# A change to a kernel

A Trainium2 kernel in Tile. Each change is traced through the code before it is run; then its result is given, and at the end why.

## The inputs

From the reference program:

~~~python
kernel_name = 'mk_macaron_d1_jaxref_r8_867f2d'
_drawn_inputs = setup_inputs
def setup_inputs(seed: int=0):
    np.random.seed(seed)
    _w = jnp.asarray
    def _L0_attn_setup():
        import jax, jax.numpy as jnp
        import numpy as np
        B, L, D = (2, 256, 128)
        H, HD = (16, 64)
        LD = 32
        key = jax.random.key(seed)
        ks = jax.random.split(key, 6)
        s = lambda fan_in: 1.0 / np.sqrt(fan_in)
        x_bld = jax.random.normal(ks[0], (B, L, D), dtype=jnp.float32)
        Wq = jax.random.normal(ks[1], (D, H, HD), dtype=jnp.float32) * s(D)
        Wkv_down = jax.random.normal(ks[2], (D, LD), dtype=jnp.float32) * s(D)
        Wk_up = jax.random.normal(ks[3], (LD, H, HD), dtype=jnp.float32) * s(LD)
        Wv_up = jax.random.normal(ks[4], (LD, H, HD), dtype=jnp.float32) * s(LD)
        Wout = jax.random.normal(ks[5], (H, HD, D), dtype=jnp.float32) * s(H * HD)
        return {'x_bld': x_bld, 'Wq': Wq, 'Wkv_down': Wkv_down, 'Wk_up': Wk_up, 'Wv_up': Wv_up, 'Wout': Wout}
    _L0_attn_in = _L0_attn_setup()
    def _L0_ffn_setup():
        import jax, jax.numpy as jnp
        import numpy as np
        INT4_QMAX = 7.0
        def simulate_quantize_int4(w):
            scale = jnp.max(jnp.abs(w)) / INT4_QMAX
            q = jnp.clip(jnp.round(w / scale), -8.0, 7.0)
            return q * scale
        key = jax.random.key(seed)
        k_x, k_w, k_bias, k_a, k_b = jax.random.split(key, 5)
        d_in, features, rank = (128, 128, 16)
        x = jax.random.normal(k_x, (4, 1024, d_in), dtype=jnp.float32)
        kernel = jax.random.normal(k_w, (d_in, features), dtype=jnp.float32)
        bias = jax.random.normal(k_bias, (features,), dtype=jnp.float32)
        a = jax.random.normal(k_a, (d_in, rank), dtype=jnp.float32) * (1.0 / np.sqrt(d_in))
        b = jax.random.normal(k_b, (rank, features), dtype=jnp.float32) * 0.01
        return {'x': x, 'kernel': kernel, 'bias': bias, 'a': a, 'b': b}
    _L0_ffn_in = _L0_ffn_setup()
    _d = {'L0_attn_x_bld': _L0_attn_in['x_bld'], 'L0_attn_Wq': _L0_attn_in['Wq'], 'L0_attn_Wkv_down': _L0_attn_in['Wkv_down'], 'L0_attn_Wk_up': _L0_attn_in['Wk_up'], 'L0_attn_Wv_up': _L0_attn_in['Wv_up'], 'L0_attn_Wout': _L0_attn_in['Wout'], 'L0_ffn_kernel': _L0_ffn_in['kernel'], 'L0_ffn_bias': _L0_ffn_in['bias'], 'L0_ffn_a': _L0_ffn_in['a'], 'L0_ffn_b': _L0_ffn_in['b']}
    _x0 = _d['L0_attn_x_bld']
    _d['L0_attn_x_bld'] = jax.random.normal(jax.random.fold_in(jax.random.key(seed), 1), (16, 512, 128), dtype=_x0.dtype)
    del _x0
    return _d
def setup_inputs(seed=0):
    import zlib
    import numpy as np
    out = dict(_drawn_inputs(seed))
    spreads = {}
    factors = {'L0_ffn_a': 8.0, 'L0_ffn_b': 8.0}
    for name, (base, spread) in spreads.items():
        noise = np.random.default_rng([zlib.crc32(name.encode()), seed]).standard_normal(out[name].shape)
        drawn = base * np.exp(spread * noise) if base else spread * noise
        out[name] = jnp.asarray(drawn.astype(out[name].dtype))
    for name, factor in factors.items():
        out[name] = (out[name] * factor).astype(out[name].dtype)
    return out
~~~

## The kernel

This version passes the check below.

~~~python
from contextlib import ExitStack
import concourse.bass as bass
import concourse.tile as tile
from concourse import bass_isa, mybir
from concourse.bass import ts
from concourse.masks import make_causal_mask, make_identity
from concourse._compat import with_exitstack
F32 = mybir.dt.float32
BF16 = mybir.dt.bfloat16
AF = mybir.ActivationFunctionType
ALU = mybir.AluOpType
AX = mybir.AxisListType
PSUM = bass.MemoryType.PSUM
P = 128
EPS = 1e-5
MASK = -1e30
ROUND = 12582912.0
@with_exitstack
def macaron_kernel(
    ctx: ExitStack,
    tc: tile.TileContext,
    x: bass.AP,
    wq_t: bass.AP,
    wkv: bass.AP,
    wk_t: bass.AP,
    wv_t: bass.AP,
    wout: bass.AP,
    ffn_w: bass.AP,
    ffn_bias: bass.AP,
    ffn_a_t: bass.AP,
    ffn_b: bass.AP,
    out: bass.AP,
):
    nc = tc.nc
    B, L, D = x.shape
    LD = wkv.shape[1]
    R = ffn_b.shape[0]
    HD = 64
    H = wq_t.shape[0] // HD
    NT = L // P
    NW = H * HD // P
    HG = P // LD
    NG = H // HG
    assert D == P and NT * P == L and L <= 512 and HG == 4 and H % HG == 0
    scale = HD**-0.5
    assert scale == 0.125
    const = ctx.enter_context(tc.tile_pool(name="const", bufs=1))
    small = ctx.enter_context(tc.tile_pool(name="small", bufs=6))
    io = ctx.enter_context(tc.tile_pool(name="io", bufs=3))
    act2 = ctx.enter_context(tc.tile_pool(name="act2", bufs=2))
    probs = ctx.enter_context(tc.tile_pool(name="probs", bufs=2))
    dram = ctx.enter_context(tc.tile_pool(name="dram", bufs=4, space=bass.MemoryType.DRAM))
    ps_s = ctx.enter_context(tc.tile_pool(name="ps_s", bufs=2, space=PSUM))
    ps_t = ctx.enter_context(tc.tile_pool(name="ps_t", bufs=1, space=PSUM))
    ps_o = ctx.enter_context(tc.tile_pool(name="ps_o", bufs=1, space=PSUM))
    ps_m = ctx.enter_context(tc.tile_pool(name="ps_m", bufs=1, space=PSUM))
    ctx.enter_context(tc.manual_schedule())
    nc.scalar.preload_act_table_set("natural_log_exp_and_others")
    def load_x(b):
        x_sb = io.tile([P, NT, D], F32, tag="x", name=f"x_{b}")
        nc.sync.dma_start(x_sb, x[b].rearrange("(t p) d -> p t d", p=P))
        return x_sb
    xs = {0: load_x(0)}
    w_sb = const.tile([P, D], F32, tag="w_sb", name="w_sb")
    nc.scalar.dma_start(w_sb, ffn_w)
    a_sb = const.tile([R, D], F32, tag="a_sb", name="a_sb")
    nc.scalar.dma_start(a_sb, ffn_a_t)
    b_sb = const.tile([R, D], F32, tag="b_sb", name="b_sb")
    nc.scalar.dma_start(b_sb, ffn_b)
    bias_sb = const.tile([P, D], F32, tag="bias_sb", name="bias_sb")
    nc.scalar.dma_start(bias_sb, ffn_bias.partition_broadcast(P))
    wkv_sb = const.tile([P, LD], F32, tag="wkv_sb", name="wkv_sb")
    nc.scalar.dma_start(wkv_sb, wkv)
    def load_heads(src, n, name):
        t = const.tile([P, NW, n], F32, tag=name, name=name)
        nc.sync.dma_start(t, src.rearrange("(t p) n -> p t n", p=P))
        return t
    wq_sb = load_heads(wq_t, D, "wq_sb")
    wk_sb = load_heads(wk_t, LD, "wk_sb")
    xs[1] = load_x(1)
    wv_sb = load_heads(wv_t, LD, "wv_sb")
    wo_sb = load_heads(wout, D, "wo_sb")
    ident = const.tile([P, P], F32, tag="ident", name="ident")
    make_identity(nc, ident)
    ones_b = const.tile([P, P], BF16, tag="ones_b", name="ones_b")
    nc.vector.memset(ones_b, 1.0)
    ones_f = const.tile([P, P], F32, tag="ones_f", name="ones_f")
    nc.vector.memset(ones_f, 1.0)
    terms = []
    for k in range(2):
        t3 = const.tile([P, NT, P], BF16, tag=f"terms{k}", name=f"terms{k}")
        nc.vector.memset(t3, 0.0)
        terms.append(t3)
    ident_b = const.tile([P, P], BF16, tag="ident_b", name="ident_b")
    nc.vector.tensor_copy(ident_b, ident)
    eye_b = const.tile([P, LD], BF16, tag="eye_b", name="eye_b")
    for h in range(HG):
        rows = slice(h * LD, (h + 1) * LD)
        nc.vector.tensor_copy(eye_b[rows, :], ident[rows, ts(h, LD)])
    eye2_b = const.tile([P, 2, LD], BF16, tag="eye2_b", name="eye2_b")
    for k in range(2):
        nc.vector.tensor_copy(eye2_b[:, k, :], eye_b)
    mask_w = const.tile([P, NT, P], BF16, tag="mask_w", name="mask_w")
    nc.gpsimd.memset(mask_w, 0.0)
    def masks():
        for h in range(HG):
            rows = slice(h * LD, (h + 1) * LD)
            nc.gpsimd.affine_select(
                mask_w[rows, :, :], mask_w[rows, :, :], pattern=[[-LD, NT], [1, P]],
                compare_op=ALU.is_ge, fill=MASK, base=0, channel_multiplier=-1,
            )
    idle = ps_o.tile([P, 512], F32, tag="o", name="idle")
    def keep_clock(n):
        for _ in range(n):
            nc.tensor.matmul(idle[:, :P], lhsT=ident, rhs=ident, start=True, stop=True)
    def split(v, n, name):
        c = const.tile([P, n], F32, tag=f"{name}_c", name=f"{name}_c")
        hi = const.tile([P, n], F32, tag=f"{name}_hi", name=f"{name}_hi")
        lo = const.tile([P, n], F32, tag=f"{name}_lo", name=f"{name}_lo")
        nc.vector.tensor_scalar(c, v, 4097.0, None, ALU.mult)
        nc.vector.tensor_tensor(hi, c, v, ALU.subtract)
        nc.vector.tensor_tensor(hi, c, hi, ALU.subtract)
        nc.vector.tensor_tensor(lo, v, hi, ALU.subtract)
        return hi, lo
    def divisor(den, name):
        rden = const.tile([P, 1], F32, tag=f"{name}_r", name=f"{name}_r")
        nc.vector.reciprocal(rden, den)
        nden = const.tile([P, 1], F32, tag=f"{name}_n", name=f"{name}_n")
        nc.vector.tensor_scalar(nden, den, -1.0, None, ALU.mult)
        return (rden, *split(nden, 1, f"{name}_sd"))
    def divide(num, den, n, name):
        rden, d_hi, d_lo = den
        q = const.tile([P, n], F32, tag=f"{name}_q", name=f"{name}_q")
        nc.vector.tensor_scalar(q, num, rden, None, ALU.mult)
        q_hi, q_lo = split(q, n, f"{name}_sq")
        rest = const.tile([P, n], F32, tag=f"{name}_e", name=f"{name}_e")
        nc.vector.scalar_tensor_tensor(rest, q_hi, d_hi, num, ALU.mult, ALU.add)
        nc.vector.scalar_tensor_tensor(rest, q_hi, d_lo, rest, ALU.mult, ALU.add)
        nc.vector.scalar_tensor_tensor(rest, q_lo, d_hi, rest, ALU.mult, ALU.add)
        nc.vector.scalar_tensor_tensor(rest, q_lo, d_lo, rest, ALU.mult, ALU.add)
        nc.vector.scalar_tensor_tensor(q, rest, rden, q, ALU.mult, ALU.add)
        return q
    seven = const.tile([P, 1], F32, tag="seven", name="seven")
    nc.vector.memset(seven, 7.0)
    seven = divisor(seven, "qs")
    w_eff = const.tile([P, D], F32, tag="w_eff", name="w_eff")
    def largest_weight():
        wmax = const.tile([P, 1], F32, tag="wmax", name="wmax")
        nc.vector.tensor_reduce(wmax, w_sb, AX.X, ALU.max, apply_absolute_value=True)
        tp = ps_m.tile([P, 512], F32, tag="m", name="wmax_t")
        nc.tensor.transpose(tp[:1, :P], wmax, ident)
        top = const.tile([1, 1], F32, tag="wtop", name="wtop")
        nc.vector.tensor_reduce(top, tp[:1, :P], AX.X, ALU.max)
        row = const.tile([1, P], F32, tag="wrow", name="wrow")
        nc.vector.tensor_scalar(row, ones_f[:1, :], top, None, ALU.mult)
        tp = ps_m.tile([P, 512], F32, tag="m", name="wrow_t")
        nc.tensor.transpose(tp[:, :1], row, ident[:1, :1])
        wmax_all = const.tile([P, 1], F32, tag="wmax_all", name="wmax_all")
        nc.vector.tensor_copy(wmax_all, tp[:, :1])
        return wmax_all
    def quantised(qscale, ab):
        quant = divide(w_sb, divisor(qscale, "qw"), D, "qw")
        nc.vector.tensor_scalar(quant, quant, ROUND, -ROUND, ALU.add, ALU.add)
        nc.vector.tensor_scalar(quant, quant, 7.0, -8.0, ALU.min, ALU.max)
        nc.vector.tensor_scalar(quant, quant, qscale, None, ALU.mult)
        nc.vector.tensor_tensor(w_eff, ab[:, :D], quant, ALU.add)
        nc.vector.tensor_scalar(w_eff, w_eff, 0.5, None, ALU.mult)
    wqk = const.tile([P, NW, 2, LD], F32, tag="wqk", name="wqk")
    wqk_flat = wqk.rearrange("p t r c -> p (t r c)")
    wqk_ps = ps_s.tile([P, 2, 512], F32, tag="sx", name="wqk_ps")
    def query_weights():
        for t in range(NW):
            for r in range(2):
                rows = slice(r * HD, (r + 1) * HD)
                nc.tensor.matmul(
                    wqk_ps[:, r, ts(t, LD)], lhsT=wq_sb[rows, t, :], rhs=wk_sb[rows, t, :],
                    start=True, stop=True,
                )
    def query_weights_out():
        for r in range(2):
            nc.vector.tensor_scalar(
                wqk[:, :, r, :],
                wqk_ps[:, r, : NW * LD].rearrange("p (t c) -> p t c", c=LD),
                scale, None, ALU.mult,
            )
    wvo = const.tile([P, NG, D], F32, tag="wvo", name="wvo")
    def value_weights():
        for r in range(2):
            rows = slice(r * HD, (r + 1) * HD)
            acc = ps_m.tile([P, 512], F32, tag="m", name=f"wvo_ps{r}")
            for g in range(NG):
                for j in range(r, HG, 2):
                    nc.tensor.matmul(
                        acc[ts(j, LD), ts(g, D)], lhsT=wv_sb[rows, (g * HG + j) // 2, :],
                        rhs=wo_sb[rows, (g * HG + j) // 2, :], start=True, stop=True,
                    )
            for j in range(r, HG, 2):
                nc.vector.tensor_copy(
                    wvo[ts(j, LD), :, :], acc[ts(j, LD), : NG * D].rearrange("p (g d) -> p g d", d=D)
                )
            yield
    wkv4 = const.tile([P, HG, LD], F32, tag="wkv4", name="wkv4")
    wkv4_flat = wkv4.rearrange("p j c -> p (j c)")
    def latent_weights():
        for j in range(HG):
            nc.vector.tensor_copy(wkv4[:, j, :], wkv_sb)
    bias_bc = bias_sb.unsqueeze(1).to_broadcast([P, NT, D])
    def ln_stats(src, name, st, blocks):
        if "stats" not in st:
            st["stats"] = small.tile([P, NT, nc.vector.BN_STATS_DIM], F32, tag="stats", name=f"st_{name}")
            st["mv"] = small.tile([P, NT, 2], F32, tag="mv", name=f"mv_{name}")
        for t in blocks:
            nc.vector.bn_stats(st["stats"][:, t, :], src[:, t, :])
        for t in blocks:
            nc.vector.bn_aggr(st["mv"][:, t, :], st["stats"][:, t, :])
        if blocks[-1] == NT - 1:
            st["v"] = small.tile([P, NT], F32, tag="v", name=f"v_{name}")
            nc.vector.tensor_scalar(st["v"], st["mv"][:, :, 1], EPS, 1.0, ALU.add, ALU.mult)
    def ln_rstd(name, st):
        y = st["y"] = small.tile([P, NT], F32, tag="y", name=f"y_{name}")
        nc.scalar.activation(y, st["v"], AF.Ln)
        nc.scalar.activation(y, y, AF.Exp, scale=-0.5)
    def ln_apply(src, name, st):
        v, y = st["v"], st["y"]
        e = small.tile([P, NT], F32, tag="e", name=f"e_{name}")
        nc.vector.tensor_tensor(e, y, y, ALU.mult)
        nc.vector.tensor_tensor(e, e, v, ALU.mult)
        nc.vector.tensor_scalar(e, e, -0.5, 1.5, ALU.mult, ALU.add)
        nc.vector.tensor_tensor(y, y, e, ALU.mult)
        xn = st["xn"] = act2.tile([P, NT, D], F32, tag="xn", name=f"xn_{name}")
        for t in range(NT):
            nc.vector.tensor_scalar(
                xn[:, t, :], src[:, t, :], st["mv"][:, t, 0:1], st["y"][:, t : t + 1],
                ALU.subtract, ALU.mult,
            )
    def ln_turn(name, st, tag):
        tp = ps_m.tile([P, 512], F32, tag="m", name=f"tp_{name}")
        for t in range(NT):
            nc.tensor.transpose(tp[:, ts(t, P)], st["xn"][:, t, :], ident)
        xnt = st["t"] = act2.tile([P, L], F32, tag=tag, name=f"{tag}_{name}")
        nc.scalar.copy(xnt, tp[:, :L])
    def with_bias(src, name, engine):
        xb = act2.tile([P, NT, D], F32, tag="xb", name=f"xb_{name}")
        engine.tensor_tensor(xb, src, bias_bc, ALU.add)
        return xb
    def product(dst, w, mv, start=True, stop=True):
        for h in range(HG):
            nc.tensor.matmul(
                dst[ts(h, LD), :], lhsT=w[:, ts(h, LD)], rhs=mv, start=start, stop=stop, skip_group_check=True
            )
    def ffn(xnt, xb, name, tag, bufs):
        fp = ps_m.tile([P, NT, D], F32, tag="m", name=f"fp_{name}")
        for t in range(NT):
            product(fp[:, t, :], xnt[:, ts(t, P)], w_eff)
        dst = io.tile([P, NT, D], F32, tag=tag, name=f"{tag}_{name}", bufs=bufs)
        nc.vector.tensor_tensor(dst, fp, xb, ALU.add)
        return dst
    def front(b, st):
        x_sb = xs.pop(b)
        if b + 2 < B:
            xs[b + 2] = load_x(b + 2)
        na, nb = f"a{b}", f"b{b}"
        a, c = {}, {}
        ln_stats(x_sb, na, a, (0, 1))
        yield
        ln_stats(x_sb, na, a, (2, 3))
        yield
        if b:
            xb = with_bias(x_sb, na, nc.gpsimd)
            yield
        ln_rstd(na, a)
        yield
        ln_apply(x_sb, na, a)
        yield
        ln_turn(na, a, "xnt")
        yield
        if not b:
            xb = with_bias(x_sb, na, nc.vector)
            yield
        x1 = st["x1"] = ffn(a["t"], xb, na, "x1", 6)
        yield
        ln_stats(x1, nb, c, (0, 1))
        yield
        ln_stats(x1, nb, c, (2, 3))
        yield
        ln_rstd(nb, c)
        yield
        ln_apply(x1, nb, c)
        yield
        ln_turn(nb, c, "xnt_b")
        xnt = c["t"]
        yield
        mp = ps_m.tile([P, 512], F32, tag="m", name=f"kt_ps_{b}")
        product(mp[:, :L], wkv4_flat, xnt)
        kt = st["kt"] = act2.tile([P, L], F32, tag="kt", name=f"kt_{b}", bufs=3)
        nc.vector.tensor_copy(kt, mp[:, :L])
        yield
        qt = st["qt"] = act2.tile([P, NG, L], F32, tag="qt", name=f"qt_{b}", bufs=3)
        def query(g, mp):
            product(mp, wqk_flat[:, ts(g, P)], xnt)
            nc.scalar.copy(qt[:, g, :], mp)
        if b:
            query(0, ps_m.tile([P, L], F32, tag="m", name=f"qt_ps_{b}_0"))
        else:
            query(0, ps_t.tile([P, 2, 512], F32, tag="tx", name=f"qt_ps_{b}_0")[:, 0, :])
        yield
        query(1, ps_m.tile([P, L], F32, tag="m", name=f"qt_ps_{b}_1"))
        yield
        mp = ps_m.tile([P, NT, LD], F32, tag="m", name=f"lat_ps_{b}")
        for t in range(NT):
            product(mp[:, t, :], xnt[:, ts(t, P)], wkv_sb)
        lat = st["lat"] = act2.tile([P, NT, LD], F32, tag="lat", name=f"lat_{b}", bufs=3)
        nc.vector.tensor_copy(lat, mp)
        yield
        for g in range(2, NG):
            query(g, ps_m.tile([P, L], F32, tag="m", name=f"qt_ps_{b}_{g}"))
            yield
    FRONT_STEPS = (-4, -3, -3, -2, 0.5, 1, 4, 5, 6, 6, 7.5, 9, 13, 14, 16, 17, 20, 23)
    FIRST_STEPS = (1, 2, 7, 9)
    SECOND_STEPS = (0, 0, 0, 1, 2.5, 3, 4, 5, 6, 6, 7.5, 8, 13, 14, 16, 17, 20, 23)
    TAIL_STEPS = (5, 6, 7, 9, 10, 11, 12, 13.5, 15, 17, 19)
    LAST_STEPS = (2, 3, 4, 4, 5, 5, 6, 6.5, 8, 8, 9)
    def tail(b, st):
        x2 = io.tile([P, NT, D], F32, tag="x2", name=f"x2_{b}")
        c, nm = {}, f"c{b}"
        for t in range(NT):
            yp = ps_m.tile([P, D], F32, tag="m", name=f"yp_{b}_{t}")
            for g in range(NG):
                product(yp, st["ot"][:, g, ts(t, P)], wvo[:, g, :], g == 0, g == NG - 1)
            nc.vector.tensor_tensor(x2[:, t, :], yp, st["x1"][:, t, :], ALU.add)
            yield
            if t == 2:
                ln_stats(x2, nm, c, (0, 1))
                yield
        ln_stats(x2, nm, c, (2, 3))
        yield
        ln_rstd(nm, c)
        yield
        ln_apply(x2, nm, c)
        yield
        ln_turn(nm, c, "xnt_c")
        yield
        xb = with_bias(x2, nm, nc.gpsimd if b < B - 2 else nc.vector)
        yield
        x3 = ffn(c["t"], xb, nm, "x3", 3)
        nc.sync.dma_start(out[b].rearrange("(t p) d -> p t d", p=P), x3)
        yield
    STEP = [(k, u, p) for u, k in ((0, 0), (0, 1), (0, 2), (1, 0), (1, 1)) for p in (0, 1)]
    T_BLOCKS = (((0, 0, 512, 0),), ((3, 384, 128, 0), (1, 128, 384, P)))
    def s_parts(sc, st, g, kind, u, pair):
        small_, large = [], []
        diag = (sc[:, :, 384:].unsqueeze(2), sc[:, :, 256:].rearrange("p k (d n) -> p k d n", d=2),
                sc.rearrange("p k (u n) -> p k u n", u=2)[:, :, :, P:])[kind]
        for s in range(NT):
            for k in range(2):
                rows = ts(2 * pair + k, LD)
                small_.append((diag[:, k, :, ts(s, LD)], mask_w[rows, s, :],
                               eye2_b[rows, : diag.shape[2], :], s == 0, False))
        for i, v, col in (((3, u, 0),), ((2, u, 0), (0, u, 384)), ((1, 0, 0), (1, 1, 256)))[kind]:
            n = (i + 1) * P
            for k in range(2):
                rows = ts(2 * pair + k, LD)
                large.append((sc[:, k, col : col + n], st["qt"][rows, g + v, ts(i, P)], st["kt"][rows, :n],
                              False, True))
        return small_, large
    def t_parts(sc, st, g, kind, u, pair):
        small_, large = [], []
        for k in range(2):
            h = 2 * pair + k
            rows = ts(h, LD)
            bank = sc[:, k, :]
            if kind < 2:
                for n_, (j, q0, n, col) in enumerate(T_BLOCKS[kind]):
                    small_.append((bank[:, col : col + n], ones_b[h * LD : h * LD + 3, :],
                                   st["rows", g + u][h * LD : h * LD + 3, q0 : q0 + n], n_ == 0, False))
                    large.append((bank[:, col : col + n], st["kt"][rows, ts(j, P)],
                                  st["qt"][rows, g + u, q0 : q0 + n], False, True))
            else:
                both = bank.rearrange("p (b u n) -> p u b n", b=2, u=2)
                for v in range(2):
                    small_.append((both[:, v], ones_b[h * LD : h * LD + 3, :],
                                   st["rows", g + v][h * LD : h * LD + 3, 256:].rearrange("p (b n) -> p b n", b=2),
                                   v == 0, False))
                large.append((both, st["kt"][rows, ts(2, P)],
                              st["qt"][rows, g : g + 2, 256:].rearrange("p u (b n) -> p u b n", b=2), False, True))
        half = len(small_) // 2
        small_ = [x for two in zip(small_[:half], small_[half:]) for x in two]
        half = len(large) // 2
        return small_, [x for two in zip(large[:half], large[half:]) for x in two]
    def probabilities(st, g, kind):
        if ("pt", kind, g) not in st:
            st["pt", kind, g] = probs.tile(
                [P, 2, 4, 2, P], F32, tag=f"pt{kind}", name=f"pt{kind}_{st['b']}_{g}", bufs=1 if kind == 2 else 2
            )
        return st["pt", kind, g]
    def burst(s_at, t_at, r):
        kind, u, pair = STEP[r]
        lists = []
        if t_at:
            st, g = t_at
            pool, tag = (ps_s, "sx") if r % 2 and not s_at else (ps_t, "tx")
            tx = pool.tile([P, 2, 512], F32, tag=tag, name=f"tx_{st['b']}_{g}_{r}")
            lists.append(t_parts(tx, st, g, kind, u, pair))
        if s_at:
            st, g = s_at
            sx = ps_s.tile([P, 2, 512], F32, tag="sx", name=f"sx_{st['b']}_{g}_{r}")
            lists.append(s_parts(sx, st, g, kind, u, 1 - pair))
        for size in range(2):
            seqs = [x[size] for x in lists]
            for i in range(0, max(map(len, seqs), default=0), 2):
                for seq in seqs:
                    for dst, w, mv, first, last in seq[i : i + 2]:
                        nc.tensor.matmul(dst, lhsT=w, rhs=mv, start=first, stop=last, skip_group_check=True)
        if s_at:
            st, g = s_at
            if ("nmax", g) not in st:
                st["nmax", g] = small.tile([P, 2, NT, HG], F32, tag="nmax", name=f"nmax_{st['b']}_{g}")
            nmax = st["nmax", g]
            heads = ts(1 - pair, 2)
            if kind < 2:
                for i, col in (((3, 0),), ((2, 0), (0, 384)))[kind]:
                    nc.vector.tensor_reduce(
                        nmax[:, u, i, heads], sx[:, :, col : col + (i + 1) * P], AX.X, ALU.max, negate=True
                    )
            else:
                nc.vector.tensor_reduce(
                    nmax[:, :, 1, heads], sx.rearrange("p k (u n) -> p u k n", u=2), AX.X, ALU.max, negate=True
                )
        if t_at:
            st, g = t_at
            pt = probabilities(st, g + (u if kind < 2 else 0), kind)[:, pair]
            nc.scalar.activation(
                pt.rearrange("p b k n -> p k b n"), tx.rearrange("p k (b n) -> p k b n", n=P), AF.Exp
            )
            diag = pt[:, : (1 if kind == 0 else 2)].rearrange("p b k n -> p (b k) n")
            nc.gpsimd.affine_select(
                diag, diag, pattern=[[0, diag.shape[1]], [1, P]], compare_op=ALU.is_ge,
                fill=0.0, base=0, channel_multiplier=-1,
            )
    def maxima(st, g, u):
        t3 = terms[u].rearrange("p i (h c) -> p i h c", c=LD)
        left = st["nmax", g][:, u]
        for k in range(3):
            nc.gpsimd.tensor_copy(t3[:, :, :, k], left)
            if k < 2:
                rest = small.tile([P, NT, HG], F32, tag=f"rest{k}", name=f"rest{k}_{st['b']}_{g + u}")
                nc.gpsimd.tensor_tensor(rest, left, t3[:, :, :, k], ALU.subtract)
                left = rest
    def maxima_t(st, g, u):
        tp = ps_m.tile([P, NT, P], F32, tag="m", name=f"mt_{st['b']}_{g + u}")
        for i in range(NT):
            product(tp[:, i, :], terms[u][:, i, :], ident_b)
        rows = st["rows", g + u] = act2.tile([P, L], BF16, tag="rows", name=f"rows_{st['b']}_{g + u}", bufs=4)
        nc.vector.tensor_copy(rows, tp.rearrange("p i q -> p (i q)"))
    def add_01(st, g, pair):
        if pair == 0:
            st["b01", g] = probs.tile([P, 2, 3, 2, P], F32, tag="b01", name=f"b01_{st['b']}_{g}")
        nc.gpsimd.tensor_tensor(
            st["b01", g][:, pair], st["pt", 0, g][:, pair, 1:], st["pt", 1, g][:, pair, 1:], ALU.add
        )
    def add_23(st, g, u):
        both = st["b23", g + u] = probs.tile([P, 2, 2, P], F32, tag="b23", name=f"b23_{st['b']}_{g + u}", bufs=1)
        nc.gpsimd.tensor_tensor(both, st["pt", 2, g][:, :, 2 + u], st["pt", 1, g + u][:, :, 0], ALU.add)
    PIECES = {"0a": ((0, 0, 2, 0, 0),), "0b": ((0, 2, 4, 0, 256),), "1a": ((1, 1, 3, 1, 128),),
              "1b": ((1, 3, 4, 1, 384), (1, 0, 1, 3, 384)), "2": ((2, 0, 4, 2, 256),)}
    def pieces(st, g, u, which):
        for kind, lo, hi, j, q in PIECES[which]:
            if kind < 2:
                tile_ = st["pt", kind, g + u][:, :, lo:hi]
            else:
                tile_ = st["pt", 2, g].rearrange("p r (b u) k n -> p r u b k n", u=2)[:, :, u]
            yield [tile_[:, h // 2, :, h % 2, :] for h in range(HG)], j, q, P * tile_.shape[2]
    def values(st, g, u, *parts):
        if parts[0] == "0a":
            st["o_ps", u] = ps_o.tile([P, 512], F32, tag="o", name=f"o_{st['b']}_{g + u}")
        o_ps = st["o_ps", u]
        for which in parts:
            for heads, j, q, n in pieces(st, g, u, which):
                for h in range(HG):
                    nc.tensor.matmul(
                        o_ps[ts(h, LD), q : q + n].rearrange("p (b n) -> p b n", n=P),
                        lhsT=st["lat"][:, j, :], rhs=heads[h],
                        start=which == "0a", stop=True, skip_group_check=True,
                    )
        if parts[-1] == "2":
            st["osb", g + u] = act2.tile([P, L], F32, tag="osb", name=f"osb_{st['b']}_{g + u}", bufs=4)
            nc.scalar.copy(st["osb", g + u], o_ps)
    def sums(st, g, u):
        b, g1 = st["b"], g + u
        s_ps = ps_o.tile([P, 512], F32, tag="o", name=f"s_{b}_{g1}")
        tiles = ((st["pt", 0, g1][:, :, :1], 0), (st["b01", g1], P), (st["pt", 2, g][:, :, u : u + 1], 256),
                 (st["b23", g1].unsqueeze(2), 384))
        for n_, (tile_, q) in enumerate(tiles):
            for h in range(HG):
                nc.tensor.matmul(
                    s_ps[ts(h, LD), q : q + P * tile_.shape[2]].rearrange("p (b n) -> p b n", n=P),
                    lhsT=ones_f[:, :LD], rhs=tile_[:, h // 2, :, h % 2, :],
                    start=n_ == 0, stop=True, skip_group_check=True,
                )
        ssb = act2.tile([P, L], F32, tag="ssb", name=f"ssb_{b}_{g1}", bufs=3)
        nc.scalar.copy(ssb, s_ps)
        sums_d = dram.tile([HG, L], F32, tag="sums", name=f"sums_{b}_{g1}")
        for h in range(HG):
            nc.sync.dma_start(sums_d[h : h + 1], ssb[h * LD : h * LD + 1, :])
        st["sums", g1] = small.tile([P, HG * L // P], F32, tag="sum", name=f"sum_{b}_{g1}")
        nc.sync.dma_start(st["sums", g1], sums_d.rearrange("h n -> (h n)").rearrange("(p n) -> p n", p=P))
    def direct(st, g):
        return st["b"] == B - 1 and g >= NG - 2
    def outputs(st, g, u, half, bank):
        g1 = g + u
        p0, p1, p2 = st["pt", 0, g1], st["pt", 1, g1], st["pt", 2, g].rearrange("p r (b u) k n -> p r u b k n", u=2)[:, :, u]
        if half == 0:
            parts = [(p0[:, :, :2], 0, 0), (p1[:, :, 1:2], 1, P)]
        else:
            parts = [(p0[:, :, 2:], 0, 0), (p1[:, :, 2:], 1, 0), (p2, 2, 0), (p1[:, :, :1], 3, P)]
        for col, first in ((0, True), (256, False)):
            for n_, (tile_, j, q) in enumerate(parts):
                for h in range(HG):
                    nc.tensor.matmul(
                        bank[ts(h, LD), col + q : col + q + P * tile_.shape[2]].rearrange("p (b n) -> p b n", n=P),
                        lhsT=ones_f[:, :LD] if col else st["lat"][:, j, :], rhs=tile_[:, h // 2, :, h % 2, :],
                        start=first and n_ == 0, stop=True, skip_group_check=True,
                    )
        rec = act2.tile([P, 256], F32, tag="late", name=f"late_{g1}_{half}")
        nc.vector.reciprocal(rec, bank[:, 256:])
        nc.vector.tensor_tensor(turned(st)[:, g1, ts(half, 256)], bank[:, :256], rec, ALU.mult)
    def turned(st):
        if "ot" not in st:
            st["ot"] = act2.tile([P, NG, L], F32, tag="ot", name=f"ot_{st['b']}")
        return st["ot"]
    def reciprocals(st, g):
        rec = small.tile([P, HG * L // P], F32, tag="rec", name=f"rec_{st['b']}_{g}")
        nc.vector.reciprocal(rec, st["sums", g])
        recs = dram.tile([HG, L], F32, tag="recs", name=f"recs_{st['b']}_{g}")
        nc.sync.dma_start(recs.rearrange("h n -> (h n)").rearrange("(p n) -> p n", p=P), rec)
        rb = st["rb", g] = act2.tile([P, L], F32, tag="rb", name=f"rb_{st['b']}_{g}", bufs=3)
        for h in range(HG):
            nc.sync.dma_start(rb[ts(h, LD), :], recs[h : h + 1, :].partition_broadcast(LD))
    def normalise(st, g):
        nc.gpsimd.tensor_tensor(turned(st)[:, g, :], st["osb", g], st["rb", g], ALU.mult)
    def last_tail(st):
        b = st["b"]
        yp = ps_s.tile([P, 2, 512], F32, tag="sx", name=f"yp_{b}")[:, 0, :].rearrange("p (t d) -> p t d", d=D)
        def project(g):
            for t in range(NT):
                nc.tensor.matmul(
                    yp[:, t, :], lhsT=st["ot"][:, g, ts(t, P)], rhs=wvo[:, g, :],
                    start=(g == 0 and t == 0), stop=(g == NG - 1), skip_group_check=True,
                )
        for g in range(NG - 1):
            project(g)
            yield
        project(NG - 1)
        x2 = io.tile([P, NT, D], F32, tag="x2", name=f"x2_{b}")
        stats = small.tile([P, NT, nc.vector.BN_STATS_DIM], F32, tag="stats", name=f"st_c{b}")
        mv = small.tile([P, NT, 2], F32, tag="mv", name=f"mv_c{b}")
        nc.vector.tensor_tensor(x2, yp, st["x1"], ALU.add)
        for t in range(NT):
            nc.vector.bn_stats(stats[:, t, :], x2[:, t, :])
        for t in range(NT):
            nc.vector.bn_aggr(mv[:, t, :], stats[:, t, :])
        v, y, e = (small.tile([P, NT], F32, tag=k, name=f"{k}_c{b}") for k in "vye")
        nc.vector.tensor_scalar(v, mv[:, :, 1], EPS, 1.0, ALU.add, ALU.mult)
        nc.scalar.activation(y, v, AF.Ln)
        nc.scalar.activation(y, y, AF.Exp, scale=-0.5)
        nc.vector.tensor_tensor(e, y, y, ALU.mult)
        nc.vector.tensor_tensor(e, e, v, ALU.mult)
        nc.vector.tensor_scalar(e, e, -0.5, 1.5, ALU.mult, ALU.add)
        nc.vector.tensor_tensor(y, y, e, ALU.mult)
        xn = act2.tile([P, NT, D], F32, tag="xn", name=f"xn_c{b}")
        xnt = act2.tile([P, NT, P], F32, tag="xnt_c", name=f"xnt_c_c{b}")
        tps = ps_s.tile([P, 2, 512], F32, tag="sx", name=f"tp_c{b}")
        fp = ps_o.tile([P, NT, D], F32, tag="o", name=f"fp_c{b}")
        x3 = io.tile([P, NT, D], F32, tag="x3", name=f"x3_c{b}")
        for t in range(NT):
            nc.vector.tensor_scalar(xn[:, t, :], x2[:, t, :], mv[:, t, 0:1], y[:, t : t + 1], ALU.subtract, ALU.mult)
        nc.vector.tensor_tensor(x2, x2, bias_bc, ALU.add)
        for t in range(NT):
            nc.tensor.transpose(tps[:, t // 2, ts(t % 2, P)], xn[:, t, :], ident)
        for u in range(2):
            nc.scalar.copy(xnt[:, ts(u, 2), :], tps[:, u, : 2 * P].rearrange("p (t n) -> p t n", n=P))
        for t in range(NT):
            nc.tensor.matmul(fp[:, t, :], lhsT=xnt[:, t, :], rhs=w_eff, start=True, stop=True)
        for u in range(2):
            nc.vector.tensor_tensor(x3[:, ts(u, 2), :], fp[:, ts(u, 2), :], x2[:, ts(u, 2), :], ALU.add)
            queue = nc.scalar if u else nc.sync
            queue.dma_start(out[b].rearrange("(t p) d -> p t d", p=P)[:, ts(u, 2), :], x3[:, ts(u, 2), :])
        yield
    states = [{"b": b} for b in range(B)]
    groups = [(states[b], g) for b in range(B) for g in range(0, NG, 2)]
    N = len(groups)
    STEPS = len(STEP)
    first = front(0, states[0])
    masks()
    keep_clock(6)
    next(first)
    next(first)
    next(first)
    wmax_all = largest_weight()
    qscale = divide(wmax_all, seven, 1, "qs")
    query_weights()
    nc.vector.tensor_scalar(bias_sb, bias_sb, 0.5, None, ALU.mult)
    next(first)
    next(first)
    ab = ps_m.tile([P, 512], F32, tag="m", name="ab")
    nc.tensor.matmul(ab[:, :D], lhsT=a_sb, rhs=b_sb, start=True, stop=True)
    quantised(qscale, ab)
    keep_clock(14)
    next(first)
    next(first)
    next(first)
    next(first)
    next(first)
    query_weights_out()
    latent_weights()
    keep_clock(16)
    next(first)
    next(first)
    next(first)
    next(first)
    def at(n):
        return groups[n] if 0 <= n < N else None
    WINDOW = NG // 2 * STEPS
    LAST = (N + 1) * STEPS
    todo = {}
    def plan(gen, base, steps):
        for x in steps:
            todo.setdefault(base + x, []).append(gen)
    plan(first, 0, FIRST_STEPS)
    for b in range(1, B):
        plan(front(b, states[b]), (b - 1) * WINDOW, SECOND_STEPS if b == 1 else FRONT_STEPS)
    for b in range(B - 1):
        plan(tail(b, states[b]), (b + 2) * WINDOW, LAST_STEPS if b == B - 2 else TAIL_STEPS)
    plan(value_weights(), 0, (25, 26))
    plan(last_tail(states[B - 1]), LAST, (0, 0, 1, 1))
    VALUES = {3: (0, "0a"), 4: (0, "0b"), 5: (0, "1a"), 6: (0, "1b"), 7: (0, "2"), 9: (1, "0a"),
              0: (1, "0b"), 1: (1, "1a", "1b", "2")}
    for step in range(LAST + 2):
        slot, r = divmod(step, STEPS)
        s_at, t_at, p_at, n_at = (at(slot - k) for k in range(4))
        def parts(when):
            gens = todo.pop(when, ())
            for gen in gens:
                next(gen, None)
            return bool(gens)
        parts(step - 0.5)
        if s_at and r == 6:
            maxima(*s_at, 0)
        if t_at and r == 0:
            maxima(*t_at, 1)
        if s_at or t_at:
            burst(s_at, t_at, r)
        if t_at and not direct(*t_at):
            st, g = t_at
            kind, u, pair = STEP[r]
            if kind == 1:
                add_01(st, g + u, pair)
            if r == 5:
                add_23(st, g, 0)
            if r == 9:
                add_23(st, g, 1)
        for at_, when_r, when_n, u in ((p_at, 1, None, 0), (p_at, None, 4, 0), (p_at, 6, 9 if slot == N else None, 1), (n_at, None, 1, 1)):
            if at_ and not direct(*at_) and not (at_ is n_at and slot > N):
                st, g = at_
                if r == when_r:
                    reciprocals(st, g + u)
                if r == when_n:
                    normalise(st, g + u)
        if s_at and r == 8:
            maxima_t(*s_at, 0)
        if t_at and r == 2:
            maxima_t(*t_at, 1)
        some = r in (3, 9) and parts(step)
        if r in VALUES:
            u, *which = VALUES[r]
            at_ = t_at if r > 2 else p_at
            if at_ and not direct(*at_):
                values(*at_, u, *which)
        for at_, when, u in ((t_at, 8, 0), (p_at, 2, 1)):
            if at_ and r == when and not direct(*at_):
                sums(*at_, u)
        if t_at and direct(*t_at) and r in (5, 7):
            outputs(*t_at, 0, r // 7, ps_o.tile([P, 512], F32, tag="o", name=f"o_last_{r}"))
        if p_at and direct(*p_at):
            bank = ps_t.tile([P, 2, 512], F32, tag="tx", name="o_last_t")[:, 0, :] if r else ps_o.tile([P, 512], F32, tag="o", name="o_last_o")
            outputs(*p_at, 1, r, bank)
        if not parts(step) and not some and not t_at:
            keep_clock(1)
    assert not todo
def kernel(
    L0_attn_x_bld, L0_attn_Wq, L0_attn_Wkv_down, L0_attn_Wk_up, L0_attn_Wv_up, L0_attn_Wout,
    L0_ffn_kernel, L0_ffn_bias, L0_ffn_a, L0_ffn_b,
):
    import numpy as np
    import concourse.bacc as bacc
    from concourse.bass_utils import run_bass_kernel_spmd
    def heads_first(w):
        w = np.asarray(w)
        return w.reshape(w.shape[0], -1).T
    wout = np.asarray(L0_attn_Wout)
    bias = np.asarray(L0_ffn_bias)
    ins = {
        "x": L0_attn_x_bld,
        "wq_t": heads_first(L0_attn_Wq),
        "wkv": L0_attn_Wkv_down,
        "wk_t": heads_first(L0_attn_Wk_up),
        "wv_t": heads_first(L0_attn_Wv_up),
        "wout": wout.reshape(-1, wout.shape[2]),
        "ffn_w": L0_ffn_kernel,
        "ffn_bias": bias.reshape(1, -1),
        "ffn_a_t": np.asarray(L0_ffn_a).T,
        "ffn_b": L0_ffn_b,
    }
    nc = bacc.Bacc("TRN2", target_bir_lowering=False, num_devices=1)
    arrays, args = {}, []
    for name, a in ins.items():
        a = np.ascontiguousarray(a)
        arrays[f"in_{name}_dram"] = a
        args.append(
            nc.dram_tensor(f"in_{name}_dram", a.shape, mybir.dt.from_np(a.dtype), kind="ExternalInput").ap()
        )
    shape = arrays["in_x_dram"].shape
    args.append(nc.dram_tensor("out_0_dram", shape, F32, kind="ExternalOutput").ap())
    with tile.TileContext(nc) as tc:
        macaron_kernel(tc, *args)
    r = run_bass_kernel_spmd(nc, [arrays], core_ids=[0])
    return r.results[0]["out_0_dram"]
~~~

## The check

Each version is built for the chip and then run in the instruction-level simulator with its race detector on. The run must end, and the outputs must be finite and agree with the reference within bounds. A version can fail by a data race, a semaphore race, a deadlock, NaN or inf, wrong values, a read of memory that it has not written, or a refusal by the build. The simulator fills memory that was never written with NaN and refuses most reads of bytes that still belong to an earlier tile. Tile gives a tile its slot at its first write; tiles of one tag take their slots in the order in which the code first writes them, while other ready work may be reordered; a deadlock over slots is found when the kernel is built.

## Change 1, to the kernel above

~~~diff
--- before.py
+++ after.py
@@ -91,6 +91,10 @@
         t3 = const.tile([P, NT, P], BF16, tag=f"terms{k}", name=f"terms{k}")
         nc.vector.memset(t3, 0.0)
         terms.append(t3)
+    eps = const.tile([P, 1], F32, tag="eps", name="eps")
+    nc.vector.memset(eps, EPS)
+    centre = const.tile([P, P], F32, tag="centre", name="centre")
+    nc.vector.tensor_scalar(centre, ident, -1.0 / D, None, ALU.add)
     ident_b = const.tile([P, P], BF16, tag="ident_b", name="ident_b")
     nc.vector.tensor_copy(ident_b, ident)
     eye_b = const.tile([P, LD], BF16, tag="eye_b", name="eye_b")
@@ -144,9 +148,11 @@
     nc.vector.memset(seven, 7.0)
     seven = divisor(seven, "qs")
     w_eff = const.tile([P, D], F32, tag="w_eff", name="w_eff")
-    def largest_weight():
+    def largest_of_rows():
         wmax = const.tile([P, 1], F32, tag="wmax", name="wmax")
         nc.vector.tensor_reduce(wmax, w_sb, AX.X, ALU.max, apply_absolute_value=True)
+        return wmax
+    def largest_weight(wmax):
         tp = ps_m.tile([P, 512], F32, tag="m", name="wmax_t")
         nc.tensor.transpose(tp[:1, :P], wmax, ident)
         top = const.tile([1, 1], F32, tag="wtop", name="wtop")
@@ -165,6 +171,11 @@
         nc.vector.tensor_scalar(quant, quant, qscale, None, ALU.mult)
         nc.vector.tensor_tensor(w_eff, ab[:, :D], quant, ALU.add)
         nc.vector.tensor_scalar(w_eff, w_eff, 0.5, None, ALU.mult)
+    w_mid = const.tile([P, D], F32, tag="w_mid", name="w_mid")
+    def centred():
+        mid = ps_m.tile([P, 512], F32, tag="m", name="w_mid_ps")
+        nc.tensor.matmul(mid[:, :D], lhsT=centre, rhs=w_eff, start=True, stop=True)
+        nc.vector.tensor_copy(w_mid, mid[:, :D])
     wqk = const.tile([P, NW, 2, LD], F32, tag="wqk", name="wqk")
     wqk_flat = wqk.rearrange("p t r c -> p (t r c)")
     wqk_ps = ps_s.tile([P, 2, 512], F32, tag="sx", name="wqk_ps")
@@ -213,32 +224,35 @@
             nc.vector.bn_stats(st["stats"][:, t, :], src[:, t, :])
         for t in blocks:
             nc.vector.bn_aggr(st["mv"][:, t, :], st["stats"][:, t, :])
-        if blocks[-1] == NT - 1:
-            st["v"] = small.tile([P, NT], F32, tag="v", name=f"v_{name}")
-            nc.vector.tensor_scalar(st["v"], st["mv"][:, :, 1], EPS, 1.0, ALU.add, ALU.mult)
     def ln_rstd(name, st):
         y = st["y"] = small.tile([P, NT], F32, tag="y", name=f"y_{name}")
-        nc.scalar.activation(y, st["v"], AF.Ln)
+        nc.scalar.activation(y, st["mv"][:, :, 1], AF.Ln, bias=eps)
         nc.scalar.activation(y, y, AF.Exp, scale=-0.5)
+    def ln_newton(name, st):
+        var, y = st["mv"][:, :, 1], st["y"]
+        e = small.tile([P, NT], F32, tag="e", name=f"e_{name}")
+        r = st["r"] = small.tile([P, NT], F32, tag="r", name=f"r_{name}")
+        cols = [slice(t, t + 1) for t in range(NT)]
+        for t in cols:
+            nc.vector.tensor_scalar(e[:, t], var[:, t], EPS, y[:, t], ALU.add, ALU.mult)
+        for t in cols:
+            nc.vector.tensor_scalar(e[:, t], e[:, t], y[:, t], -0.5, ALU.mult, ALU.mult)
+        for t in cols:
+            nc.vector.tensor_scalar(r[:, t], e[:, t], 1.5, y[:, t], ALU.add, ALU.mult)
     def ln_apply(src, name, st):
-        v, y = st["v"], st["y"]
-        e = small.tile([P, NT], F32, tag="e", name=f"e_{name}")
-        nc.vector.tensor_tensor(e, y, y, ALU.mult)
-        nc.vector.tensor_tensor(e, e, v, ALU.mult)
-        nc.vector.tensor_scalar(e, e, -0.5, 1.5, ALU.mult, ALU.add)
-        nc.vector.tensor_tensor(y, y, e, ALU.mult)
-        xn = st["xn"] = act2.tile([P, NT, D], F32, tag="xn", name=f"xn_{name}")
+        xn = act2.tile([P, NT, D], F32, tag="xn", name=f"xn_{name}")
         for t in range(NT):
             nc.vector.tensor_scalar(
-                xn[:, t, :], src[:, t, :], st["mv"][:, t, 0:1], st["y"][:, t : t + 1],
-                ALU.subtract, ALU.mult,
+                xn[:, t, :], src[:, t, :], st["mv"][:, t, 0:1], st["r"][:, t : t + 1], ALU.subtract, ALU.mult
             )
-    def ln_turn(name, st, tag):
+        return xn
+    def turn(src, name, tag, copy):
         tp = ps_m.tile([P, 512], F32, tag="m", name=f"tp_{name}")
         for t in range(NT):
-            nc.tensor.transpose(tp[:, ts(t, P)], st["xn"][:, t, :], ident)
-        xnt = st["t"] = act2.tile([P, L], F32, tag=tag, name=f"{tag}_{name}")
-        nc.scalar.copy(xnt, tp[:, :L])
+            nc.tensor.transpose(tp[:, ts(t, P)], src[:, t, :], ident)
+        xt = act2.tile([P, L], F32, tag=tag, name=f"{tag}_{name}")
+        copy(xt, tp[:, :L])
+        return xt
     def with_bias(src, name, engine):
         xb = act2.tile([P, NT, D], F32, tag="xb", name=f"xb_{name}")
         engine.tensor_tensor(xb, src, bias_bc, ALU.add)
@@ -248,13 +262,17 @@
             nc.tensor.matmul(
                 dst[ts(h, LD), :], lhsT=w[:, ts(h, LD)], rhs=mv, start=start, stop=stop, skip_group_check=True
             )
-    def ffn(xnt, xb, name, tag, bufs):
+    def ffn(xt, st, xb, name, tag, bufs):
         fp = ps_m.tile([P, NT, D], F32, tag="m", name=f"fp_{name}")
         for t in range(NT):
-            product(fp[:, t, :], xnt[:, ts(t, P)], w_eff)
+            product(fp[:, t, :], xt[:, ts(t, P)], w_mid)
         dst = io.tile([P, NT, D], F32, tag=tag, name=f"{tag}_{name}", bufs=bufs)
-        nc.vector.tensor_tensor(dst, fp, xb, ALU.add)
+        for t in range(NT):
+            nc.vector.scalar_tensor_tensor(
+                dst[:, t, :], fp[:, t, :], st["r"][:, t : t + 1], xb[:, t, :], ALU.mult, ALU.add
+            )
         return dst
+    spare = {}
     def front(b, st):
         x_sb = xs.pop(b)
         if b + 2 < B:
@@ -265,19 +283,14 @@
         yield
         ln_stats(x_sb, na, a, (2, 3))
         yield
-        if b:
-            xb = with_bias(x_sb, na, nc.gpsimd)
-            yield
         ln_rstd(na, a)
         yield
-        ln_apply(x_sb, na, a)
-        yield
-        ln_turn(na, a, "xnt")
-        yield
-        if not b:
-            xb = with_bias(x_sb, na, nc.vector)
-            yield
-        x1 = st["x1"] = ffn(a["t"], xb, na, "x1", 6)
+        xt = turn(x_sb, na, "xt_a", nc.vector.tensor_copy if b else nc.scalar.copy)
+        yield
+        ln_newton(na, a)
+        xb = with_bias(x_sb, na, nc.gpsimd if b else nc.vector)
+        yield
+        x1 = st["x1"] = ffn(xt, a, xb, na, "x1", 6)
         yield
         ln_stats(x1, nb, c, (0, 1))
         yield
@@ -285,10 +298,10 @@
         yield
         ln_rstd(nb, c)
         yield
-        ln_apply(x1, nb, c)
-        yield
-        ln_turn(nb, c, "xnt_b")
-        xnt = c["t"]
+        ln_newton(nb, c)
+        xn = ln_apply(x1, nb, c)
+        yield
+        xnt = turn(xn, nb, "xnt_b", nc.scalar.copy)
         yield
         mp = ps_m.tile([P, 512], F32, tag="m", name=f"kt_ps_{b}")
         product(mp[:, :L], wkv4_flat, xnt)
@@ -306,25 +319,29 @@
         yield
         query(1, ps_m.tile([P, L], F32, tag="m", name=f"qt_ps_{b}_1"))
         yield
-        mp = ps_m.tile([P, NT, LD], F32, tag="m", name=f"lat_ps_{b}")
-        for t in range(NT):
-            product(mp[:, t, :], xnt[:, ts(t, P)], wkv_sb)
-        lat = st["lat"] = act2.tile([P, NT, LD], F32, tag="lat", name=f"lat_{b}", bufs=3)
-        nc.vector.tensor_copy(lat, mp)
-        yield
         for g in range(2, NG):
             query(g, ps_m.tile([P, L], F32, tag="m", name=f"qt_ps_{b}_{g}"))
             yield
-    FRONT_STEPS = (-4, -3, -3, -2, 0.5, 1, 4, 5, 6, 6, 7.5, 9, 13, 14, 16, 17, 20, 23)
-    FIRST_STEPS = (1, 2, 7, 9)
-    SECOND_STEPS = (0, 0, 0, 1, 2.5, 3, 4, 5, 6, 6, 7.5, 8, 13, 14, 16, 17, 20, 23)
-    TAIL_STEPS = (5, 6, 7, 9, 10, 11, 12, 13.5, 15, 17, 19)
-    LAST_STEPS = (2, 3, 4, 4, 5, 5, 6, 6.5, 8, 8, 9)
+        bank = spare["bank"] = ps_m.tile([P, 4, NT, LD], F32, tag="m", name=f"lat_ps_{b}")
+        mp = bank[:, 1]
+        for t in range(NT):
+            product(mp[:, t, :], xnt[:, ts(t, P)], wkv_sb)
+        lat = st["lat"] = act2.tile([P, NT, LD], F32, tag="lat", name=f"lat_{b}", bufs=3)
+        spare["copy"] = lambda: nc.vector.tensor_copy(lat, mp)
+        yield
+    FRONT_STEPS = (-5, -5, -4, -3, -2, 4, 5, 6, 6, 7.5, 9, 13, 14, 16, 20, 23, 25)
+    FIRST_STEPS = (1, 5, 7, 9)
+    SECOND_STEPS = (0, 1, 2, 2, 3, 4, 5, 6, 6, 7.5, 8, 13, 14, 16, 20, 23, 25)
+    TAIL_STEPS = (5, 6, 7, 9, 10, 11, 12, 15, 17, 19)
+    LAST_STEPS = (2, 3, 4, 4, 5, 5, 6, 7, 8, 9)
     def tail(b, st):
         x2 = io.tile([P, NT, D], F32, tag="x2", name=f"x2_{b}")
         c, nm = {}, f"c{b}"
         for t in range(NT):
-            yp = ps_m.tile([P, D], F32, tag="m", name=f"yp_{b}_{t}")
+            if "bank" in spare:
+                yp = spare.pop("bank")[:, 0].rearrange("p t c -> p (t c)")
+            else:
+                yp = ps_m.tile([P, D], F32, tag="m", name=f"yp_{b}_{t}")
             for g in range(NG):
                 product(yp, st["ot"][:, g, ts(t, P)], wvo[:, g, :], g == 0, g == NG - 1)
             nc.vector.tensor_tensor(x2[:, t, :], yp, st["x1"][:, t, :], ALU.add)
@@ -336,13 +353,12 @@
         yield
         ln_rstd(nm, c)
         yield
-        ln_apply(x2, nm, c)
-        yield
-        ln_turn(nm, c, "xnt_c")
-        yield
+        xt = turn(x2, nm, "xt_c", nc.scalar.copy)
+        yield
+        ln_newton(nm, c)
         xb = with_bias(x2, nm, nc.gpsimd if b < B - 2 else nc.vector)
         yield
-        x3 = ffn(c["t"], xb, nm, "x3", 3)
+        x3 = ffn(xt, c, xb, nm, "x3", 3)
         nc.sync.dma_start(out[b].rearrange("(t p) d -> p t d", p=P), x3)
         yield
     STEP = [(k, u, p) for u, k in ((0, 0), (0, 1), (0, 2), (1, 0), (1, 1)) for p in (0, 1)]
@@ -559,30 +575,26 @@
             nc.vector.bn_stats(stats[:, t, :], x2[:, t, :])
         for t in range(NT):
             nc.vector.bn_aggr(mv[:, t, :], stats[:, t, :])
-        v, y, e = (small.tile([P, NT], F32, tag=k, name=f"{k}_c{b}") for k in "vye")
-        nc.vector.tensor_scalar(v, mv[:, :, 1], EPS, 1.0, ALU.add, ALU.mult)
-        nc.scalar.activation(y, v, AF.Ln)
-        nc.scalar.activation(y, y, AF.Exp, scale=-0.5)
-        nc.vector.tensor_tensor(e, y, y, ALU.mult)
-        nc.vector.tensor_tensor(e, e, v, ALU.mult)
-        nc.vector.tensor_scalar(e, e, -0.5, 1.5, ALU.mult, ALU.add)
-        nc.vector.tensor_tensor(y, y, e, ALU.mult)
-        xn = act2.tile([P, NT, D], F32, tag="xn", name=f"xn_c{b}")
-        xnt = act2.tile([P, NT, P], F32, tag="xnt_c", name=f"xnt_c_c{b}")
+        st_c = {"mv": mv}
+        ln_rstd(f"c{b}", st_c)
+        ln_newton(f"c{b}", st_c)
+        xnt = act2.tile([P, NT, P], F32, tag="xt_c", name=f"xt_c_c{b}")
         tps = ps_s.tile([P, 2, 512], F32, tag="sx", name=f"tp_c{b}")
         fp = ps_o.tile([P, NT, D], F32, tag="o", name=f"fp_c{b}")
         x3 = io.tile([P, NT, D], F32, tag="x3", name=f"x3_c{b}")
         for t in range(NT):
-            nc.vector.tensor_scalar(xn[:, t, :], x2[:, t, :], mv[:, t, 0:1], y[:, t : t + 1], ALU.subtract, ALU.mult)
-        nc.vector.tensor_tensor(x2, x2, bias_bc, ALU.add)
-        for t in range(NT):
-            nc.tensor.transpose(tps[:, t // 2, ts(t % 2, P)], xn[:, t, :], ident)
+            nc.tensor.transpose(tps[:, t // 2, ts(t % 2, P)], x2[:, t, :], ident)
+        xb = act2.tile([P, NT, D], F32, tag="xb", name=f"xb_c{b}")
+        nc.vector.tensor_tensor(xb, x2, bias_bc, ALU.add)
         for u in range(2):
             nc.scalar.copy(xnt[:, ts(u, 2), :], tps[:, u, : 2 * P].rearrange("p (t n) -> p t n", n=P))
         for t in range(NT):
-            nc.tensor.matmul(fp[:, t, :], lhsT=xnt[:, t, :], rhs=w_eff, start=True, stop=True)
+            nc.tensor.matmul(fp[:, t, :], lhsT=xnt[:, t, :], rhs=w_mid, start=True, stop=True)
         for u in range(2):
-            nc.vector.tensor_tensor(x3[:, ts(u, 2), :], fp[:, ts(u, 2), :], x2[:, ts(u, 2), :], ALU.add)
+            for t in (2 * u, 2 * u + 1):
+                nc.vector.scalar_tensor_tensor(
+                    x3[:, t, :], fp[:, t, :], st_c["r"][:, t : t + 1], xb[:, t, :], ALU.mult, ALU.add
+                )
             queue = nc.scalar if u else nc.sync
             queue.dma_start(out[b].rearrange("(t p) d -> p t d", p=P)[:, ts(u, 2), :], x3[:, ts(u, 2), :])
         yield
@@ -592,20 +604,21 @@
     STEPS = len(STEP)
     first = front(0, states[0])
     masks()
+    wmax = largest_of_rows()
+    next(first)
+    next(first)
+    next(first)
     keep_clock(6)
-    next(first)
-    next(first)
-    next(first)
-    wmax_all = largest_weight()
+    wmax_all = largest_weight(wmax)
     qscale = divide(wmax_all, seven, 1, "qs")
+    next(first)
     query_weights()
     nc.vector.tensor_scalar(bias_sb, bias_sb, 0.5, None, ALU.mult)
-    next(first)
-    next(first)
     ab = ps_m.tile([P, 512], F32, tag="m", name="ab")
     nc.tensor.matmul(ab[:, :D], lhsT=a_sb, rhs=b_sb, start=True, stop=True)
     quantised(qscale, ab)
-    keep_clock(14)
+    keep_clock(8)
+    centred()
     next(first)
     next(first)
     next(first)
@@ -613,7 +626,7 @@
     next(first)
     query_weights_out()
     latent_weights()
-    keep_clock(16)
+    keep_clock(20)
     next(first)
     next(first)
     next(first)
@@ -686,6 +699,9 @@
             outputs(*p_at, 1, r, bank)
         if not parts(step) and not some and not t_at:
             keep_clock(1)
+        spare.pop("bank", None)
+        if "copy" in spare:
+            spare.pop("copy")()
     assert not todo
 def kernel(
     L0_attn_x_bld, L0_attn_Wq, L0_attn_Wkv_down, L0_attn_Wk_up, L0_attn_Wv_up, L0_attn_Wout,
~~~

### Trace

1. The hunks, in the diff's order.
 - Constants: `eps` [P,1], `centre` [P,P] (`ident` minus 1/D).
 - `largest_of_rows` is split from `largest_weight`. `w_mid` and `centred()` use one `ps_m` tile "m".
 - Layer norm: tag `v` goes and tag `r` comes. `ln_newton` is new, `Ln` takes `bias=eps`, and `turn` transposes any source.
 - `ffn` multiplies by `w_mid` and scales the PSUM result by `st["r"]`.
 - `front`: new segment order, and lat moved last into `bank[:, 1]`. Its copy is put off in `spare["copy"]`. The step tables change.
 - `tail`: first `yp` may use `spare["bank"][:, 0]`.
 - `last_tail`: tags `xt_c`, `xb`, and `w_mid`.
 - Prologue order, and the end of each step runs the put-off copy.

2. Is the algebra right? `centre` is symmetric, so `lhsT=centre, rhs=w_eff` gives (I - J/D) w_eff, with J the all-ones matrix. Then r * (x @ w_mid) equals ((x - mean) * r) @ w_eff. Newton gives e=(var+EPS)*y, then e*y*(-0.5), then (e+1.5)*y, the old formula. Values agree up to rounding.

3. Are the new names written first? `eps` and `centre` are written by `nc.vector` before use, `centre` after `make_identity`. `w_mid` is written in `centred()`, after `quantised`; its first reader is segment 6 of `front(0)`. The halved `bias_sb` precedes `with_bias` in segment 5. `r` is written in `ln_newton` before `ffn` and `ln_apply`. All are closed by code order and tile dependencies.

4. Are the operands legal? `scalar_tensor_tensor` reads `fp` from PSUM and `xb` from SBUF, so only one tensor input is in PSUM. The PSUM page of the Trainium skill allows at most one. `turn` with `nc.vector.tensor_copy` reads PSUM and writes SBUF. GpSimd's `with_bias` touches SBUF only.

5. SBUF in bytes per partition, small tiles rounded to 32.
 - const before is about 26072.
 - io: 6144+12288+6144+6144 = 30720.
 - act2: five 4096 tags 20480, kt 6144, qt 24576, lat 1536, rows 4096, osb 8192, ssb 6144, late 2048, ot 16384, rb 6144 = 95744.
 - probs: 16384+16384+8192+12288+2048 = 55296.
 - small: 608*6 = 3648.
 - The sum is 211480. Growth is 32+512+512 = 1056, so 212536, against about 208 KiB = 212992. It fits, and by more without rounding; this is tight. The `v` to `r` and `xnt` to `xt_a` swaps are neutral.
 - PSUM stays at 4+2+1+1 = 8 banks; `bank` is 4*4*32*4 = 2048 bytes, exactly one.

6. Do the step tables match the yields? `front` has stats, stats, rstd, turn, newton+xb, x1, stats, stats, rstd, apply, turn, kt, q0, q1, q2, q3, lat = 17. `FRONT_STEPS` and `SECOND_STEPS` have 17 each. For b=0 the prologue runs 3+1+5+4 = 13 and `FIRST_STEPS` 4. `tail` has 10 segments, and both its tables have 10. kt and q0 of b=0 fall after `query_weights_out` and `latent_weights`. No generator falls short.

7. Does data arrive in time? For b>=1, q1 lands at 20(b-1)+16, q2 at 20b, q3 at 20b+3 and lat at 20b+5. Group g=2 starts at 20b+10, and values first read lat at 20b+13. For b=0, q1 is at 1, before kind 2 at step 4; q2 is at 5, q3 at 7, lat at 9. The order holds.

8. Does sharing one bank spoil sums? The lat matmuls each start and stop on columns 128..255; `yp` uses 0..127. On the PSUM page of the Trainium skill, `first_mm` clears bits over bank and quadrant, not data. The lat products are complete single matmuls issued before `yp`'s group, so their data remains. The four `yp` groups are in different quadrants, each with one start at g=0. No sum is lost.

9. Who else takes a "m" tile between the lat matmuls and the put-off copy? `ps_m` has `bufs=1`. The copy runs only at the end of the step. For b=0, step 9 has no other planned generator, since `SECOND_STEPS` has 8 and then 13. For a middle b=5, step 105 holds front(5) lat, front(6) segment 7 (stats, no PSUM), then tail(3), whose first `yp` pops `bank`. For b=15, step 305 holds tail(13) with the same reuse. These trips allocate nothing between.

10. The remaining trip is b=1: base (1-1)*20 = 0, lat at step 25. Which generators are in `todo[25]`? In plan order they are front(1) segment 17, front(2) segment 7 (base 20, step 5), and then `plan(value_weights(), 0, (25, 26))`. The last line is unchanged. Formerly front(1) ended at 23, so 25 was free of it. `value_weights` does not look in `spare`; it calls `acc = ps_m.tile([P, 512], F32, tag="m", name="wvo_ps0")` and writes it by matmuls.

11. Following step 25. The order written is: lat matmuls into `lat_ps_1`; front(2) statistics; matmuls into `wvo_ps0`; two `nc.vector.tensor_copy` of `wvo` from `acc`; only then `spare.pop("copy")()`, a vector copy reading `lat_ps_1`. The first matmul on `wvo_ps0` needs the sole slot. That slot is released after all accessors of `lat_ps_1`, and the lat copy is one of them. The lat copy stands on the Vector queue behind the wvo copies, which wait for the `wvo_ps0` matmuls. The cycle is matmul, release, lat copy, wvo copies, matmul.

12. Can reordering break the cycle? The lat copy's only data need is the lat matmuls, so a free scheduler could lift it over the wvo copies. The kernel enters `tc.manual_schedule()`, and its steps are laid out by hand, which suggests each queue keeps the written order. The printed lines do not show what that mode does inside. With written order, the Vector queue is strict FIFO by the TensorE page of the Trainium skill, so nothing gets round the wait.

13. Weighing. Values, operands, step counts and the shared bank for b>=2 close; SBUF fits narrowly. The fault to expect is at step 25, where the only "m" slot is requested while a read of its former tile is still to be issued behind work on the new tile. In written order this is certain on every run and found when slots are allotted, before any wrong data. The forecast is a slot deadlock, with doubt only about reordering under the manual schedule.

Verdict before the run: it deadlocks (chance of passing: 19 in 100).

### Result

The version deadlocked.

~~~text
DeadlockException: Deadlock detected!
Tile wvo_ps0_1413 (needed by I-1414, InstMatmult from kernel.py::204) is waiting for a slot of tag 'm' of pool 'ps_m' (bufs=1); all of that tag's slots are held by lat_ps_1_1389.
If the tiles on a line above must be live at the same time, raise bufs= for their tag or give some of them another tag.
  line 740, in kernel: with tile.TileContext(nc) as tc:
~~~

## Trying a fix

Steps 10 and 11 of the trace already found this fault: the message's `wvo_ps0_1413`, wanted by matmult I-1414, is the first `acc` of `value_weights`, and `lat_ps_1_1389` is the step-25 `bank` holding the only slot of "m" (`bufs=1`).

~~~diff
--- before.py
+++ after.py
@@ -645,5 +645,5 @@
     for b in range(B - 1):
         plan(tail(b, states[b]), (b + 2) * WINDOW, LAST_STEPS if b == B - 2 else TAIL_STEPS)
-    plan(value_weights(), 0, (25, 26))
+    plan(value_weights(), 0, (26, 27))
     plan(last_tail(states[B - 1]), LAST, (0, 0, 1, 1))
     VALUES = {3: (0, "0a"), 4: (0, "0b"), 5: (0, "1a"), 6: (0, "1b"), 7: (0, "2"), 9: (1, "0a"),
~~~

At the end of step 25 the put-off copy now precedes both `acc` tiles. Steps 26 and 27 hold no other request for tag "m", and `wvo` is complete long before `tail(0)` first reads it at step 45. Later lat steps lend their bank to a tail. No tile is added. The remaining risk is the narrow SBUF total, or a value or race fault that the deadlock hid; neither looks likely. Chance of passing: 85 in 100.

The patched version passed the check.

The run confirms that the deadlock is gone and that the outputs pass with the rest of the change in place; the patched version was not run on a chip. The patch cures the fault: the put-off copy is traced before `value_weights` asks for its bank. It gives up one step of earliness for both halves of `wvo`, and `tail(0)` first reads it at step 45.

## Why change 1 failed

With `bufs=1`, every access of the old tile must be able to finish before the first write of the next tile of that tag. The rule comes from the check's statement on first writes and from the message. In the passing kernel lat was copied directly after its matmuls, before the `yield`, and `front(1)` ended at step 23, so `(25, 26)` was safe.

The trace in hindsight. The forecast before the run was right, and by the real cause; steps 10 and 11 decided it.

Step 5 is false in one sum: "const before is about 26072". The printed const tiles, small ones rounded to 32, add up to 26016. The totals become 211424 and 212480, and the margin grows by 56 bytes; that the space suffices is unchanged, and the patched version, with the same tiles, passed.

Step 12 rested on a guess about `tc.manual_schedule()`. The result settles that no reordering freed the slot. The pass of the patched version settles the checker's view of the values, the operands and the shared bank.

To carry over. When a change puts off a read of a tile whose tag has no spare buffer, list every request for that tag written before the put-off read, those of one-off generators such as `value_weights` and of direct calls included, and check that the read does not stand behind work that waits for a tile so requested.
